# A change to a kernel

A Trainium2 kernel in raw Bass. Each change is traced through the code before it is run; then its result is given, and at the end why.

## The inputs

From the reference program:

~~~python
kernel_name = 'mk_flamingo_gated_d1_seqx_r4_d19e44'
~~~

The reference program's inputs, by name, type and shape:

~~~text
x: float32 [4, 512, 256]
ctx_768: float32 [4, 1024, 192]
g_xattn: float32 [1]
g_ffn: float32 [1]
L0_xattn_Wq: float32 [256, 256]
L0_xattn_bq: float32 [256]
L0_xattn_Wk: float32 [192, 256]
L0_xattn_bk: float32 [256]
L0_xattn_Wv: float32 [192, 256]
L0_xattn_bv: float32 [256]
L0_xattn_Wo: float32 [256, 256]
L0_xattn_bo: float32 [256]
L0_ffn_norm_weight: float32 [256]
L0_ffn_router_w: float32 [8, 256]
L0_ffn_sw1: float32 [256, 1024]
L0_ffn_sb1: float32 [1024]
L0_ffn_sw2: float32 [1024, 256]
L0_ffn_sb2: float32 [256]
L0_ffn_ew1: float32 [8, 256, 1024]
L0_ffn_eb1: float32 [8, 1024]
L0_ffn_ew2: float32 [8, 1024, 256]
L0_ffn_eb2: float32 [8, 256]
~~~

## The kernel

This version passes the check below. Parts that the changes do not touch are left out, as marked.

~~~python
from contextlib import ExitStack
import concourse.bass as bass
from concourse import mybir
ALU = mybir.AluOpType
ACT = mybir.ActivationFunctionType
AX = mybir.AxisListType
F32 = mybir.dt.float32
F32R = mybir.dt.float32r
BF16 = mybir.dt.bfloat16
I32 = mybir.dt.int32
U32 = mybir.dt.uint32
P = 128
# ... lines 13 to 19 left out
def flamingo_block(nc, x, ctx_kv, g_xattn, g_ffn, wq, bq, wk, bk, wv, bv, wo, bo,
                   norm_w, router_w, sw1, sb1, sw2, sb2, ew1, eb1, ew2, eb2, out):
    B, NQ, D = x.shape
    _, NK, CK = ctx_kv.shape
    E, _, H = ew1.shape
    HEADS, DH, BLK = 16, 16, 32
    PH = P // DH
# ... lines 27 to 30 left out
    KD = D // P
    CT = CK - P
    HM = H // P
    GROUPS = HEADS // 4
    CHUNK = 2 * P
# ... lines 36 to 38 left out
    LISTED = HALF + SLOTS
    CAP = B * NQ + CHUNK
    S, F, HF = "shared", "routed, two tiles of tokens", "routed, one tile of tokens"
# ... lines 42 to 46 left out
        kind, c = CHUNKS[i]
# ... lines 48 to 53 left out
        kind, j = ROUTED[s - 1]
# ... lines 55 to 61 left out
    DEEP = 7
    W_K, W_V, W_Q, W_O = range(4)
# ... lines 64 to 75 left out
    with ExitStack() as top:
        def sem(name):
            return top.enter_context(nc.semaphore(name))
        def sb(name, shape, dt=F32, scope=top):
# ... lines 80 to 82 left out
        wo_p = [sb(f"wo_p{i}", [P, KD, D], F32R) for i in range(2)]
        ident = sb("ident", [P, P])
        before = sb("before", [P, P])
        ones = sb("ones", [P, P])
        bo_bc = sb("bo_bc", [P, D])
        tanh_g = sb("tanh_g", [P, 2])
        g_bc = sb("g_bc", [P, 2])
        rw_t = sb("rw_t", [P, KD, E])
        bv_col = sb("bv_col", [P, KD])
# ... lines 92 to 106 left out
        one = ExitStack()
        raw = ExitStack()
        w_raw = sb("w_raw", [P, 4, 512], F32, raw)
# ... lines 110 to 119 left out
        bias_rows = sb("bias_rows", [P, P], F32, rows)
# ... lines 121 to 124 left out
        wq_p = [sb(f"wq_p{i}", [P, KD, D], F32R, qkv) for i in range(2)]
        wk_p = [sb(f"wk_p{i}", [P, 2, D], F32R, qkv) for i in range(2)]
        wv_p = [sb(f"wv_p{i}", [P, 2, D], F32R, qkv) for i in range(2)]
# ... lines 128 to 188 left out
        two = ExitStack()
        raw_0 = [sb(f"w{i}_raw0", [P, 2048], F32, two) for i in (1, 2)]
        h_p0 = [sb(f"h_p0{j}", [P, HM, CHUNK], F32R, two) for j in range(2)]
        w2_p01 = sb("w2_p01", [P, HM, D], F32R, two)
        h_p10 = sb("h_p10", [P, HM, CHUNK], F32R, two)
        xt_p0 = [sb(f"xt_p0{j}", [P, KD, CHUNK], F32R, two) for j in range(2)]
        w1_p0 = [sb(f"w1_p0{j}", [P, KD, H], F32R, two) for j in range(2)]
        w2_p00 = sb("w2_p00", [P, HM, D], F32R, two)
        h_p11 = sb("h_p11", [P, HM, CHUNK], F32R, two)
# ... lines 198 to 202 left out
        set_0 = dict(raw=raw_0, w1=w1_p0, w2=w2_p0)
        b1_sb = [sb(f"b1_sb{i}", [P, HM], F32, two) for i in range(3)]
# ... lines 205 to 220 left out
        set_1 = dict(raw=[sb(f"w{i}_raw1", [P, 2048], F32, two) for i in (1, 2)],
                     w1=[sb(f"w1_p1{j}", [P, KD, H], F32R, two) for j in range(2)],
                     w2=[sb(f"w2_p1{j}", [P, HM, D], F32R, two) for j in range(2)])
        sb("beside_after", [P, 320], F32, two)
        raw_2 = sb("w1_raw2", [P, 2048], F32, two)
        w1_raw = [raw[:, :].rearrange("p (k h) -> p k h", k=KD) for raw in (set_0["raw"][0], set_1["raw"][0], raw_2)]
        w2_raw = [w["raw"][1][:, :].rearrange("p (k d) -> p k d", k=HM) for w in (set_0, set_1)]
# ... lines 228 to 230 left out
        pv = top.enter_context(nc.psum_tensor("pv", [P, 512], F32))
        mb = top.enter_context(nc.psum_tensor("mb", [P, 512], F32))
        loaded_x = [sem(f"loaded_x{n}") for n in range(B)]
        loaded_w = [sem(f"loaded_w{i}") for i in range(3)]
        loaded_wo = sem("loaded_wo")
        loaded_bias = sem("loaded_bias")
# ... lines 237 to 242 stand in the diff
        max_done = sem("max_done")
        consts_set = sem("consts_set")
        sums_set = sem("sums_set")
        sums_done = sem("sums_done")
        w_split = sem("w_split")
        tanh_done = sem("tanh_done")
        dve_step = sem("dve_step")
        pool_step = sem("pool_step")
# ... lines 251 to 328 left out
        TX, TC, Q, K, V = range(5)
        PREP = []
        for n in range(B):
            PREP += [(n, TC, i) for i in range(4)]
            if n == 0:
                PREP += [(n, K, i) for i in range(4)] + [(n, V, i) for i in range(4)]
                continue
            if n == 1:
                PREP += [(0, TX, 0), (0, TX, 1), (1, K, 0), (1, K, 1), (0, Q, 0), (0, Q, 1)]
            else:
                PREP += [(n - 1, Q, 0), (n - 1, Q, 1), (n, K, 0), (n, K, 1)]
            if n < B - 1:
                PREP += [(n, K, 2), (n, K, 3), (n, V, 0), (n, V, 1), (n, TX, 0), (n, V, 2), (n, TX, 1), (n, V, 3)]
            else:
                PREP += [(n, TX, 0), (n, TX, 1), (n, K, 2), (n, K, 3), (n, Q, 0), (n, Q, 1),
                         (n, V, 0), (n, V, 1), (n, V, 2), (n, V, 3)]
        FILLS = len(PREP)
        STATS_AT = ((0, K, 0), (1, K, 0), (1, V, 2), (2, V, 0))
        STAGED = [(n, kind, j) for n, kind, j in PREP if kind in (Q, K)]
        STAGES = len(STAGED)
        BY_ACT = (TX, TC, Q, K)
# ... lines 350 to 356 stand in the diff
            return sum(not act_alone(k) for k in range(f + 1))
        def at(n, kind, j):
            return PREP.index((n, kind, j))
# ... lines 360 to 368 left out
        bias_bank = pv[:, :]
# ... lines 370 to 392 left out
        def result_of(i, t):
            if i == len(CHUNKS) - 1 and t == 1:
                return hbank(HM // 2 * i)[:, 0:D]
# ... lines 396 to 407 left out
        STEPS = ("h0 h1 h2 h3 r0 r1 r2 r3".split(), "h0 h1 r0 h2 r1 h3 r2 r3".split())
# ... lines 409 to 420 left out
        def _(sp):
            def load(dst, src, done):
                sp.dma_start(dst, src).then_inc(done, 16)
            load(ctx_raw[0][:, :, 0:CK], ctx_t[0], loaded_ctx[0])
            for i, w in ((W_K, wk), (W_V, wv)):
                load(w_raw[:, i, 0:D], w[0:P, :], loaded_w[i])
                for rows in (slice(0, CT), slice(CT, 2 * CT)):
                    load(w_raw[rows, i, D:2 * D], w[P:CK, :], loaded_w[i])
                if i == W_K:
                    load(x_sb[:, 0:QT, :], x_t[0], loaded_x[0])
            load(w_raw[:, W_Q, :].rearrange("p (k n) -> p k n", k=KD), wq.rearrange("(k p) n -> p k n", p=P), loaded_w[W_Q])
            load(ctx_raw[1][:, :, 0:CK], ctx_t[1], loaded_ctx[1])
            for n in range(1, B):
                load(x_sb[:, n * QT:(n + 1) * QT, :], x_t[n], loaded_x[n])
            wo_rows = wo.rearrange("(a k g i d) n -> g i a d k n", a=2, k=KD, g=2, i=2)
            for j in range(4):
# ... lines 437 to 442 stand in the diff
                rows, first = (q_rows, q_first) if kind == Q else (k_rows, k_first)
                cols = slice(half * 512, half * 512 + 512)
                for part in range(2):
                    if part == 0:
# ... lines 447 to 449 left out
                    src = stage_p[s % DEEP][part][:, :].bitcast(F32)
                    if n:
                        sp.dma_start(rows[n, part, m * P:(m + 1) * P, cols], src).then_inc(stage_out[s % DEEP], 16)
                        continue
                    for blk, parts in enumerate(PASSES):
                        if parts[kind == Q] == part:
                            sp.dma_start(first[m, blk].rearrange("d q n -> (d q) n")[:, cols],
                                         src).then_inc(stage_out[s % DEEP], 16)
            def stack_loads(n, h, done):
# ... lines 459 to 464 left out
                return [(stack[64 * a + DH * blk:64 * a + DH * blk + DH, pairs, :].bitcast(F32),
                         rows[n, part].rearrange("(a d pair) n -> a d pair n", a=2, d=DH)[a, :, pairs, :], done)
                        for blk, parts in enumerate(((0, 0), (0, 1), (1, 0))) for a in range(2)
                        for rows, stack, part in ((k_rows, k_stack, parts[0]), (q_rows, q_stack, parts[1]))]
            def load_stacks(n, h, done):
                for dst, src, done in stack_loads(n, h, done):
                    load(dst, src, done)
            def next_stacks(n, h):
                sp.wait_ge(scores_done, 2 * KT * ((n - 1) * GROUPS + 2 * h + 2))
                load_stacks(n, h, stack_in[h])
            written = STAGED.index((0, Q, KD - 1)) + 1
            first = stack_loads(0, 0, stack_in[0]) + stack_loads(0, 1, stack_in[1])
# ... lines 477 to 483 stand in the diff
                    for _ in range(min(3, len(first))):
                        load(*first.pop(0))
            for one_load in first:
                load(*one_load)
# ... lines 488 to 490 left out
            load(nw_bc[:, :], norm_w.rearrange("(a n) -> a n", a=1).to_broadcast([P, D]), loaded_nw)
# ... lines 492 to 538 left out
            def load_biases(s):
# ... lines 540 to 544 left out
                if s >= 3:
                    sp.wait_ge(relu_done, relus(HM // 2 * last_of(s - 3) + HM // 2 - 1))
                    sp.wait_ge(y_read, last_of(s - 3) + 1)
                sp.dma_start(b1_sb[s % 3][:, :], c1).then_inc(biases_in[s % 3], 16)
                sp.dma_start(b2_sb[s % 3][:, :], c2.to_broadcast([P, D])).then_inc(biases_in[s % 3], 16)
            def load_slot(j):
                at, tiles = listed(j + 1), tiles_of(AHEAD + j)
                row = sp.value_load(slot_row[0:1, at:at + 1], min_val=0, max_val=E * CAP - CHUNK)
# ... lines 553 to 564 left out
            for e in range(E):
                row = sp.value_load(pad_row[0:1, e:e + 1], min_val=0, max_val=E * CAP - CHUNK)
# ... lines 567 to 592 left out
            with sp.If(used > FULL):
                sp.wait_ge(y_read, len(CHUNKS))
                for k in range(LATE):
# ... lines 596 to 599 left out
                    row = sp.value_load(slot_row[0:1, j:j + 1], min_val=0, max_val=E * CAP - CHUNK)
                    load(w1_raw[0], ew1[bass.ds(e, 1)].rearrange("e d h -> (e d) h").rearrange("(k p) h -> p k h", p=P), late_in)
                    load(w2_raw[0], ew2[bass.ds(e, 1)].rearrange("e h d -> (e h) d").rearrange("(k p) d -> p k d", p=P), late_in)
                    load(b1_sb[0][:, :], b1_cols[1:E + 1][bass.ds(e, 1)].rearrange("e p m -> (e p) m"), late_in)
                    load(b2_sb[0][:, :], eb2[bass.ds(e, 1), :].to_broadcast([P, D]), late_in)
                    load(x_in[0][:, :, :], slot_x[bass.ds(row, CHUNK), :].rearrange("(t p) d -> p t d", p=P), late_in)
                sp.wait_ge(late_out, 32 * LATE)
                sp.wait_ge(combined, T)
                for c in range(2):
                    load(y_all[c][:, :, :], y_late[c * B * NQ:(c + 1) * B * NQ].rearrange("(t p) d -> p t d", p=P), late_back)
                for t in range(T):
                    sp.wait_ge(late_combined, t + 1)
                    load(out_t[t // QT, t % QT], x_sb[:, t, :], stored)
# ... lines 613 to 622 left out
        def _(pool):
            count = [0]
            def step(ins):
                count[0] += 1
                ins.then_inc(pool_step, 1)
                pool.wait_ge(pool_step, count[0])
            def rsqrt(which, src, eps):
                step(nc.gpsimd.tensor_scalar(ra[:, :], src, eps, None, ALU.add))
                step(nc.gpsimd.tensor_tensor(rs[:, which, :], ra[:, :], half_neg[:, :], ALU.pow))
                step(nc.gpsimd.tensor_tensor(rt[:, :], rs[:, which, :], rs[:, which, :], ALU.mult))
                step(nc.gpsimd.tensor_tensor(rt[:, :], rt[:, :], ra[:, :], ALU.mult))
                step(nc.gpsimd.tensor_scalar(rt[:, :], rt[:, :], -0.5, 1.5, ALU.mult, ALU.add))
                return nc.gpsimd.tensor_tensor(rs[:, which, :], rs[:, which, :], rt[:, :], ALU.mult)
            rounds = [0]
            def wait_stats():
                rounds[0] += 1
                pool.wait_ge(stats_done, rounds[0])
# ... lines 640 to 645 stand in the diff
                    last = nc.gpsimd.tensor_scalar(normed[:, n * QT + t, 0:D], x_sb[:, n * QT + t, :], mv[:, 0, t, 0:1],
                                                   rs[:, 0, t:t + 1], ALU.subtract, ALU.mult)
                    if t < tiles - 1:
                        step(last)
                last.then_inc(xn_done, 1)
            def norm_mlp(n):
                wait_stats()
                var = mv[:, 1, :, 1]
                step(nc.gpsimd.tensor_scalar(ms[:, :], var, LN_EPS, RMS_EPS, ALU.add, ALU.mult))
                step(nc.gpsimd.tensor_tensor(ms[:, :], ms[:, :], var, ALU.add))
                rsqrt(1, ms[:, :], 0.0).then_inc(rstd_done, 1)
                pool.wait_ge(rstd_done, rounds[0])
            step(nc.gpsimd.memset(ident[:, :], 0.0))
            nc.gpsimd.affine_select(out=ident[:, :], in_=ident[:, :], compare_op=ALU.not_equal,
# ... lines 660 to 669 stand in the diff
                nc.gpsimd.tensor_copy(raw[:, :, CK:2 * P], raw[:, :, P:CK]).then_inc(ctx_twice, 1)
            twice(0)
            step(nc.gpsimd.memset(zero_t[:, :], 0.0))
            step(nc.gpsimd.memset(before[:, :], 1.0))
# ... lines 674 to 677 left out
                                allow_small_or_imprecise_dtypes=True))
            step(nc.gpsimd.iota(iota_s[:, :], pattern=[[1, LISTED]], base=0, channel_multiplier=0,
                                allow_small_or_imprecise_dtypes=True))
            step(nc.gpsimd.iota(normed[:, :, D].bitcast(I32), pattern=[[P, T]], base=0, channel_multiplier=1))
# ... lines 682 to 692 stand in the diff
            for n in range(B):
                pool.wait_ge(xn_done, n + 1)
                at_rows = x_sb[:, n * QT:(n + 1) * QT, :]
                nc.gpsimd.tensor_tensor(at_rows, at_rows, bo_bc[:, :].unsqueeze(1).to_broadcast([P, QT, D]),
# ... lines 697 to 732 left out
            with pool.If(used > FULL):
# ... lines 734 to 742 left out
                for k in range(LATE):
                    pool.wait_ge(late_hi, 2 * (k + 1))
                    nc.gpsimd.tensor_tensor(w2_p[0][1][:, :, :], w2_raw[0], w2_p[0][0][:, :, :].bitcast(F32),
                                            ALU.subtract).then_inc(late_w2, 1)
                    pool.wait_ge(late_result, k + 1)
                    for t in range(2):
                        pool.indirect_dma_start(out=y_late, out_offset=bass.IndirectOffsetOnAxis(ap=y_row[0][:, t:t + 1], axis=0),
                                                in_=y_sb[0][:, t, :], in_offset=None).then_inc(late_out, 16)
                    pool.wait_ge(late_out, 32 * (k + 1))
            with pool.Else():
# ... lines 753 to 758 stand in the diff
                             (bias_rows[2 * KD:2 * KD + HM, :], sb1.rearrange("(m p) -> m p", p=P)),
# ... lines 760 to 770 stand in the diff
                if kind not in BY_ACT and not act_alone(f):
                    continue
                act.wait_ge(fill_done, f + 1)
                bank = prep_bank(f)
                if kind == V:
                    nc.scalar.activation(v_sb[n][:, 2 * j:2 * j + 2, :, 0:DH].rearrange("p t h d -> p (t h) d"),
                                         bank.rearrange("p (h d) -> p h d", d=DH), ACT.Copy).then_inc(act_read, 1)
                    continue
                if kind == TX:
# ... lines 780 to 782 left out
                elif kind == TC:
# ... lines 784 to 786 left out
                else:
# ... lines 788 to 791 left out
                    if s == SQUARE_W:
                        act.wait_ge(loaded_w[W_V], 48)
                        act.wait_ge(sums_set, 1)
                        nc.scalar.activation(junk[:, 0:512], w_raw[:, W_V, :], ACT.Square,
# ... lines 796 to 800 left out
                    if s == 0:
                        act.wait_ge(sums_set, 1)
# ... lines 803 to 806 left out
                if (kind, j) == (TC, 3):
                    if n == 0:
                        act.wait_ge(sums_set, 1)
                    raw = ctx_raw[n % 2][:, :, 0:CK]
                    nc.scalar.activation(raw, raw, ACT.Square, accum_out=sums[:, n:n + 1]).then_inc(sums_done, 1)
                    squares += 1
# ... lines 813 to 823 stand in the diff
                act.wait_ge(raw1_in[s % 3], 16 * (s // 3 + 1))
                if s >= 2:
                    act.wait_ge(h_done, HM // 2 * (last_of(s - 2) + 1))
# ... lines 827 to 846 left out
            def feed_forward():
                nc.scalar.activation(relu_set[:, :], half_neg[:, :], ACT.Relu)
                for i, (chunk, c) in enumerate(CHUNKS):
                    s = set_of(i)
                    act.wait_ge(biases_in[s % 3], 32 * (s // 3 + 1))
                    for q in range(HM // 2):
                        f = i * (HM // 2) + q
# ... lines 854 to 860 left out
                        if one_tile(i):
                            ms, src, copy = range(4 * (q - 2), 4 * (q - 2) + 4), quarters(f), turned(f)
                            high = h_p[i % 2][0][:, :, 0:P]
                        else:
                            ms, src, copy = range(2 * q, 2 * q + 2), hps(f), h_f[f % 2]
                            high = h_p[i % 2][0]
                        for m in ms:
                            last = nc.scalar.activation(copy[:, m % len(ms), :], src[:, m % len(ms), :], ACT.Relu,
                                                        bias=b1_sb[s % 3][:, m:m + 1])
                        for m in ms:
                            last = nc.scalar.activation(high[:, m, :], src[:, m % len(ms), :], ACT.Relu,
# ... lines 872 to 889 left out
            with act.If(used > FULL):
                for k in range(LATE):
                    act.wait_ge(late_in, 80 * (k + 1))
                    for part, raw in ((w1_p[0][0], w1_raw[0]), (w2_p[0][0], w2_raw[0])):
                        nc.scalar.activation(part[:, :, :], raw, ACT.Copy).then_inc(late_hi, 1)
# ... lines 895 to 905 left out
        def _(dve):
            v = nc.vector
            count = [0]
            def step(ins):
                count[0] += 1
                ins.then_inc(dve_step, 1)
                return count[0]
            def settle():
                dve.wait_ge(dve_step, count[0])
            def split(hi, lo, src):
                step(v.tensor_copy(hi, src))
                settle()
                return v.tensor_tensor(lo, src, hi.bitcast(F32), ALU.subtract)
# ... lines 919 to 974 left out
            def read_max(s):
                n, kind, j = STAGED[s]
                dst = q_max[:, n * KD + j:n * KD + j + 1] if kind == Q else k_max[:, n, j // 2, j % 2:j % 2 + 1]
                v.tensor_reduce(dst, stage_p[s % DEEP][0][:, :].bitcast(F32), AX.X, ALU.max,
                                apply_absolute_value=True).then_inc(max_done, 1)
            def check_ahead():
                dve.wait_ge(max_done, STAGES - KD)
                dve.wait_ge(sums_done, B + 2)
                dve.wait_ge(act_read, acts(at(B - 1, K, 3)))
# ... lines 984 to 986 left out
                shape = [P, B * KD, PH]
# ... lines 988 to 994 left out
            def check_parts():
# ... lines 996 to 998 left out
                v.tensor_tensor(bounds[:, 0:B * HEADS].rearrange("p (c q) -> p c q", q=PH), by_head[:, :, :],
                                q_max[:, :].unsqueeze(2).to_broadcast([P, B * KD, PH]), ALU.mult).then_inc(checks_done, 1)
# ... lines 1001 to 1007 left out
            def post(n, i):
                kind, t = POST[i]
                bank = filled()
                if kind == WO:
                    dve.wait_ge(bo_added, n + 1)
                    at_rows = x_sb[:, n * QT + 2 * t:n * QT + 2 * t + 2, :]
                    v.scalar_tensor_tensor(at_rows, bank[:, :].rearrange("p (t n) -> p t n", t=2), tanh_g[:, 0:1],
                                           at_rows, ALU.mult, ALU.add).then_inc(post_read, 1)
# ... lines 1016 to 1026 left out
                elif kind == LOGITS:
                    v.transpose(logits[:, :, :].rearrange("p t e -> p (t e)"), bank[:, 0:QT * BLK]).then_inc(post_read, 1)
# ... lines 1029 to 1056 left out
            def places(n, bank):
# ... lines 1058 to 1076 left out
                step(v.scalar_tensor_tensor(dest_f[:, :, :], e_all[:, :, rows], float(CAP), r_all[:, :, rows],
                                            ALU.mult, ALU.add))
# ... lines 1079 to 1081 left out
            def slot_counts():
                step(v.scalar_tensor_tensor(pad_f[:, :], iota_e[:, :], float(CAP), upto[:, QT, :], ALU.mult, ALU.add))
# ... lines 1084 to 1093 left out
                step(v.scalar_tensor_tensor(odds, fulls, -2.0, n_halves[:, :], ALU.mult, ALU.add))
                settle()
                src, dst = n_slots, scan
                for back in (1, 2, 4, 8):
                    out_ = first[:, 1:2 * E + 1] if back == 8 else dst[:, :]
                    step(v.tensor_copy(out_[:, 0:back], src[:, 0:back]))
                    step(v.tensor_tensor(out_[:, back:2 * E], src[:, back:2 * E], src[:, 0:2 * E - back], ALU.add))
                    settle()
                    src, dst = dst, scan_2 if dst is scan else scan
            def slots():
                step(v.tensor_scalar(skipped[:, :], first[:, E:E + 1], float(HALF), None, ALU.min))
                step(v.tensor_scalar(last_slot[:, :], first[:, 2 * E:2 * E + 1], -1.0, None, ALU.add))
                step(v.tensor_scalar(row_0[:, E:2 * E], iota_e[:, :], float(CAP // CHUNK), None, ALU.mult))
                step(v.scalar_tensor_tensor(row_0[:, 0:E], iota_e[:, :], float(CAP // CHUNK), fulls, ALU.mult, ALU.add))
                settle()
                step(v.tensor_tensor(n_used[:, :], first[:, 2 * E:2 * E + 1], skipped[:, :], ALU.subtract))
# ... lines 1110 to 1112 left out
                step(v.tensor_tensor(row_0[:, :], row_0[:, :], first[:, 0:2 * E], ALU.subtract))
                settle()
                shape = [P, LISTED, 2 * E - 1]
                step(v.tensor_tensor(row_step[:, :], row_0[:, 1:2 * E], row_0[:, 0:2 * E - 1], ALU.subtract))
                step(v.tensor_tensor(reached[:, :, :], slot_n[:, :].unsqueeze(2).to_broadcast(shape),
                                     first[:, 1:2 * E].unsqueeze(1).to_broadcast(shape), ALU.is_ge))
# ... lines 1119 to 1121 left out
                step(v.tensor_tensor(reached[:, :, :], reached[:, :, :],
                                     row_step[:, :].unsqueeze(1).to_broadcast(shape), ALU.mult))
                step(v.tensor_scalar(slot_wrap[:, :], slot_ef[:, :], float(E), float(-E), ALU.is_ge, ALU.mult))
# ... lines 1125 to 1131 left out
                step(v.tensor_scalar(slot_n[:, :], slot_n[:, :], float(CHUNK), None, ALU.mult))
                settle()
                v.tensor_copy(slot_row[:, :], slot_n[:, :]).then_inc(slots_done, 1)
            def norm_mlp(n):
                dve.wait_ge(rstd_done, stat_rounds[0])
                dve.wait_ge(loaded_nw, 16)
                for t in range(QT):
                    step(v.tensor_scalar(normed[:, n * QT + t, 0:D], x_sb[:, n * QT + t, :], mv[:, 1, t, 0:1],
                                         rs[:, 1, t:t + 1], ALU.subtract, ALU.mult))
                settle()
# ... lines 1142 to 1148 stand in the diff
                if (n, kind, j) == (0, K, 0):
                    dve.wait_ge(b1_read, 1)
# ... lines 1151 to 1179 stand in the diff
                    dve.wait_ge(rstd_done, 1)
                    for t in range(QT // 2, QT):
                        last = v.tensor_scalar(normed[:, t, 0:D], x_sb[:, t, :], mv[:, 0, t, 0:1], rs[:, 0, t:t + 1],
                                               ALU.subtract, ALU.mult)
# ... lines 1184 to 1201 left out
            def heads_out(g):
                k = g // 2
                step(v.reciprocal(r_sum[g % 2][:, :], o_q[g % 2][:, :, DH]))
                settle()
                step(v.tensor_tensor(on_q[k][:, :, g % 2, :], o_q[g % 2][:, :, 0:DH],
                                     r_sum[g % 2][:, :].unsqueeze(2).to_broadcast([P, NQ // BLK, DH]), ALU.mult))
                settle()
                if g % 2:
                    step(v.transpose(o_c[k][:, :], on_q[k][:, :, :, :].rearrange("p q g d -> p (q g d)")))
                    settle()
                    step(v.tensor_scalar(on_p[0][:, k, :], o_c[k][:, :], bv_col[:, k:k + 1], None, ALU.add))
                    settle()
                    v.scalar_tensor_tensor(on_p[1][:, k, :], o_c[k][:, :], bv_col[:, k:k + 1],
                                           on_p[0][:, k, :].bitcast(F32), ALU.add, ALU.subtract).then_inc(on_split, 1)
            def split_x(i):
# ... lines 1217 to 1223 left out
                if i >= 2:
                    dve.wait_ge(h_done, (i - 1) * HM // 2)
                src = bank[:, 0:KD * P * tiles].rearrange("p (k n) -> p k n", k=KD)
                split(xt_p[i % 2][0][:, :, 0:P * tiles], xt_p[i % 2][1][:, :, 0:P * tiles], src).then_inc(post_read, 1)
# ... lines 1228 to 1233 left out
            def w1_low(s):
                dve.wait_ge(w1_hi, s + 1)
                v.tensor_tensor(w1_p[s % 2][1][:, :, :], w1_raw[s % 3],
                                w1_p[s % 2][0][:, :, :].bitcast(F32), ALU.subtract).then_inc(w1_lo, 1)
            def w2_low(s):
                dve.wait_ge(w2_hi, s + 1)
                v.tensor_tensor(w2_p[s % 2][1][:, :, :], w2_raw[s % 2],
                                w2_p[s % 2][0][:, :, :].bitcast(F32), ALU.subtract).then_inc(w2_lo, 1)
# ... lines 1242 to 1261 left out
            def general_attention():
# ... lines 1263 to 1288 left out
                v.tensor_scalar(keep[:, 0:1], keep[:, 1:2], -1.0, 1.0, ALU.mult, ALU.add).then_inc(slow_num, 1)
                dve.wait_ge(slow_keep, 1)
                slowly(v.tensor_scalar(keep[:, 0:1], keep[:, 1:2], -1.0, 1.0, ALU.mult, ALU.add))
                for b in range(B):
                    for s in range(WS):
                        w = b * WS + s
                        for i in range(2):
# ... lines 1296 to 1307 left out
                            v.tensor_tensor(clip[i][:, :, :], clip[i][:, :, :], high[i][:, :, :],
                                            ALU.subtract).then_inc(slow_logits, 1)
# ... lines 1310 to 1347 left out
            def split_h(i, q):
                f = i * (HM // 2) + q
                dve.wait_ge(relu_done, relus(f))
                if one_tile(i):
                    hi, lo = (h_p[i % 2][k][:, 4 * (q - 2):4 * (q - 2) + 4, 0:P] for k in range(2))
                    src = turned(f)
                else:
                    hi, lo = (h_p[i % 2][k][:, 2 * q:2 * q + 2, :] for k in range(2))
                    src = h_f[f % 2][:, :, :]
                v.tensor_tensor(lo, src, hi.bitcast(F32), ALU.subtract).then_inc(h_split, 1)
# ... lines 1358 to 1361 left out
            def read_y(i):
# ... lines 1363 to 1373 left out
                else:
                    step(v.tensor_tensor(y_sb[i % 2][:, :, :], y, b2, ALU.add))
                    settle()
                    v.scalar_tensor_tensor(x_sb[:, 2 * c:2 * c + 2, :], y_sb[i % 2][:, :, :], tanh_g[:, 1:2],
                                           x_sb[:, 2 * c:2 * c + 2, :], ALU.mult, ALU.add).then_inc(y_read, 1)
                dve.wait_ge(y_read, i + 1)
            def base_last():
# ... lines 1381 to 1384 left out
                v.scalar_tensor_tensor(at_rows, b2_sb[s % 3][:, :].unsqueeze(1).to_broadcast([P, 2, D]), tanh_g[:, 1:2],
                                       at_rows, ALU.mult, ALU.add).then_inc(last_based, 1)
            def read_last():
# ... lines 1388 to 1390 left out
                for t, ready, count_, read in ((0, first_tile_done, 1, first_tile_read), (1, y_done, i + 1, y_read)):
                    dve.wait_ge(ready, count_)
                    v.scalar_tensor_tensor(x_sb[:, 2 * c + t, :], result_of(i, t), tanh_g[:, 1:2], x_sb[:, 2 * c + t, :],
                                           ALU.mult, ALU.add).then_inc(read, 1)
# ... lines 1395 to 1457 left out
            with dve.If(used > FULL):
                for k in range(LATE):
                    dve.wait_ge(late_in, 80 * (k + 1))
                    dve.wait_ge(late_hi, 2 * k + 1)
                    v.tensor_tensor(w1_p[0][1][:, :, :], w1_raw[0], w1_p[0][0][:, :, :].bitcast(F32),
                                    ALU.subtract).then_inc(late_w1, 1)
# ... lines 1464 to 1472 left out
                    v.tensor_tensor(y_sb[0][:, :, :], pv[:, :].rearrange("p (t n) -> p t n", t=2),
                                    b2_sb[0][:, :].unsqueeze(1).to_broadcast([P, 2, D]), ALU.add).then_inc(late_result, 1)
                dve.wait_ge(late_back, 32)
                for t in range(T):
# ... lines 1477 to 1479 left out
                    v.scalar_tensor_tensor(x_sb[:, t, :], y_all[1][:, t, :], w_top[:, t, 1:2],
                                           x_sb[:, t, :], ALU.mult, ALU.add).then_inc(late_combined, 1)
# ... lines 1482 to 1484 left out
        def _(pe):
# ... lines 1486 to 1502 left out
            def prep(f):
                n, kind, j = PREP[f]
                dst = prep_bank(f)
# ... lines 1506 to 1525 left out
                elif kind == Q:
                    pe.wait_ge(w_split, 3)
                    pe.wait_ge(dve_read, reads(at(n, TX, KD - 1)))
                    last = product(dst, lambda a, k: wq_p[a][:, k, j * P:(j + 1) * P], lambda a, k: xn_p[a][:, k, :])
                elif kind == K:
                    m, half = j % 2, j // 2
                    pe.wait_ge(w_split, 1)
                    pe.wait_ge(dve_read, reads(at(n, TC, 2 * half + 1)))
# ... lines 1534 to 1536 left out
                elif kind == V:
                    pe.wait_ge(w_split, 2)
                    for u in range(2):
                        kt = 2 * j + u
                        for i, (w, c) in enumerate(pairs_of(wv_p, slice(0, D), slice(kt * P, (kt + 1) * P))):
                            last = mm(dst[:, u * D:(u + 1) * D], c, w, start=(i == 0), stop=(i == 4))
                last.then_inc(fill_done, 1)
            def post(n, i):
                kind, t = POST[i]
                dst = bank()
                if kind == WO:
                    pe.wait_ge(on_split, KD * (n + 1))
                    for u in range(2):
                        cols = slice((2 * t + u) * P, (2 * t + u + 1) * P)
                        last = product(dst[:, u * D:(u + 1) * D], lambda a, k: on_p[a][:, k, cols],
                                       lambda a, k: wo_p[a][:, k, :])
                elif kind == TN:
                    pe.wait_ge(normed_done, n + 1)
                    for u in range(2):
                        for k in range(KD):
                            at = (u * KD + k) * P
                            last = nc.tensor.transpose(dst[:, at:at + P],
                                                       normed[:, n * QT + 2 * t + u, k * P:(k + 1) * P], ident[:, :])
                elif kind == PLACES:
                    pe.wait_ge(masks_done, n + 1)
                    m = mask_s[:, :, :].rearrange("p t e -> p (t e)")
                    mm(dst[:, 0:QT * E], before[:, :], m, start=True, stop=True)
                    last = mm(dst[:, QT * E:2 * QT * E], ones[:, :], m, start=True, stop=True)
                else:
                    pe.wait_ge(post_read, after(n, TN, 1))
                    for k in range(KD):
                        for j in range(P // BLK):
                            cols = slice(BLK * j, BLK * (j + 1))
                            last = mm(dst[BLK * j:BLK * j + E, 0:QT * BLK].rearrange("e (t c) -> e t c", c=BLK),
                                      rw_t[:, k, :], n_t[:, :, k, cols], start=(k == 0), stop=(k == KD - 1))
                last.then_inc(post_done, 1)
            def score(dst, i, a, g, kt):
                rows = slice(64 * a, 64 * a + ROWS)
                return mm(dst[:, a, :], k_stack[rows, 2 * g + i, kt * P:(kt + 1) * P],
# ... lines 1576 to 1595 left out
            def values(w, probs):
# ... lines 1597 to 1603 left out
                for j in range(4):
                    last = mm(pv[32 * j:32 * j + DH + 1, :], v_sb[b][:, kt, HEADS // 2 * (j % 2) + 2 * g + j // 2, :],
                              probs[w % len(probs)][j // 2][:, j % 2, :], start=(kt == 0), stop=(kt == KT - 1))
                last.then_inc(pv_done, 1)
# ... lines 1608 to 1616 stand in the diff
            last.then_inc(b1_read, 1)
            for f in range(4, FILLS):
                if f == 6:
                    pe.wait_ge(b1_read, 2)
                if PREP[f] == (B - 1, V, 3):
                    pe.wait_ge(checks_done, 2)
# ... lines 1623 to 1628 stand in the diff
                        pair_scores(u, scores_done)
            def turn_x(i):
                dst = bank()
                chunk, c = CHUNKS[i]
# ... lines 1633 to 1637 left out
                for k in range(KD):
                    for t in range(tiles):
                        src = (normed[:, 2 * c + t, k * P:(k + 1) * P] if chunk == S
                               else x_in[r % 2][:, t, k * P:(k + 1) * P])
                        at = (tiles * k + t) * P
                        last = nc.tensor.transpose(dst[:, at:at + P], src, ident[:, :])
# ... lines 1644 to 1685 left out
            def hidden(i, q):
                s = set_of(i)
                f = i * (HM // 2) + q
# ... lines 1689 to 1708 left out
            def results(i, e):
                s = set_of(i)
                if e == 0:
                    pe.wait_ge(w2_lo, s + 1)
                    pe.wait_ge(h_split, (i + 1) * HM // 2)
# ... lines 1714 to 1730 left out
            def feed_forward():
                for i in range(len(CHUNKS)):
                    for q in range(EIGHTHS):
# ... lines 1734 to 1738 left out
                        kind, part = STEPS[one_tile(i)][q]
# ... lines 1740 to 1797 left out
~~~

## The check

Each version is built for the chip and then run in the instruction-level simulator with its race detector on. The run must end, and the outputs must be finite and agree with the reference within bounds. A version can fail by a data race, a semaphore race, a deadlock, NaN or inf, wrong values, a read of memory that it has not written, or a refusal by the build. The simulator fills memory that was never written with NaN and refuses most reads of bytes that still belong to an earlier tile.

## Change 1, to the kernel above

~~~diff
--- before.py
+++ after.py
@@ -237,6 +237,9 @@
         bias_sorted = sem("bias_sorted")
         loaded_small = sem("loaded_small")
         loaded_nw = sem("loaded_nw")
+        loaded_bv = sem("loaded_bv")
+        wo_split = sem("wo_split")
+        w_zero = sem("w_zero")
         loaded_ctx = [sem(f"loaded_ctx{i}") for i in range(2)]
         ctx_twice = sem("ctx_twice")
         ident_set = sem("ident_set")
@@ -350,7 +353,8 @@
         CHECK_1, CHECK_2, SQUARE_W = (B - 1, Q, 0), (B - 1, V, 0), 3
         SUMS = B + 2 + STAGES - KD
         def act_alone(f):
-            return PREP[f][1] == V and PREP[f][2] % 2 == 1
+            n, kind, j = PREP[f]
+            return kind == V and (n < B - 1 or j < 2)
         def acts(f):
             return sum(PREP[k][1] in BY_ACT or act_alone(k) for k in range(f + 1))
         def reads(f):
@@ -437,6 +441,12 @@
                 for g in range(2):
                     at_p = BLK * j + DH * g
                     load(w_raw[at_p:at_p + DH, W_O, :].rearrange("p (k n) -> p k n", k=KD), wo_rows[g, j // 2, j % 2], loaded_wo)
+            bv_parts = bv.rearrange("(l k u h d) -> k h l u d", l=2, k=KD, u=2, h=2)
+            for k in range(KD):
+                for h in range(2):
+                    for i in range(2):
+                        at_p = 64 * h + BLK * i
+                        load(bv_col[at_p:at_p + BLK, k:k + 1], bv_parts[k, h, i].unsqueeze(2), loaded_bv)
             def write_rows(s):
                 n, kind, j = STAGED[s]
                 m, half = (j, 0) if kind == Q else (j % 2, j // 2)
@@ -477,7 +487,8 @@
             for s in range(STAGES):
                 write_rows(s)
                 if s == written + 1:
-                    sp.wait_ge(w_split, 4)
+                    sp.wait_ge(w_split, 3)
+                    sp.wait_ge(wo_split, 1)
                     for i in range(DEEP):
                         sp.wait_ge(stage_out[i], outs(i, written))
                 if s > written:
@@ -640,6 +651,8 @@
             def norm_x(n):
                 wait_stats()
                 rsqrt(0, mv[:, 0, :, 1], LN_EPS).then_inc(rstd_done, 1)
+                if n == 0:
+                    twice(1)
                 pool.wait_ge(rstd_done, rounds[0])
                 tiles = QT if n else QT // 2
                 for t in range(tiles):
@@ -660,10 +673,8 @@
                                     fill=1.0, base=0, pattern=[[-1, P]], channel_multiplier=1).then_inc(ident_set, 1)
             step(nc.gpsimd.memset(half_neg[:, :], -0.5))
             nc.gpsimd.memset(sums[:, :], 0.0).then_inc(sums_set, 1)
-            def row(v):
-                return v.rearrange("(a n) -> a n", a=1).to_broadcast([P, v.shape[0]])
-            for dst, src in ((bo_bc[:, :], row(bo)), (g_bc[:, 0:1], row(g_xattn)), (g_bc[:, 1:2], row(g_ffn))):
-                pool.dma_start(dst, src).then_inc(loaded_small, 16)
+            step(nc.gpsimd.memset(wk_p[1][CT:P, 1, :].bitcast(F32), 0.0))
+            nc.gpsimd.memset(wv_p[1][CT:P, 1, :].bitcast(F32), 0.0).then_inc(w_zero, 1)
             def twice(n):
                 pool.wait_ge(loaded_ctx[n % 2], 16 * (n // 2 + 1))
                 raw = ctx_raw[n % 2]
@@ -682,11 +693,18 @@
             for v in v_sb:
                 step(nc.gpsimd.memset(v[:, :, :, DH:DH + 1], 1.0))
             pool.nop().then_inc(consts_set, 1)
-            twice(1)
+            def split_wo():
+                pool.wait_ge(loaded_wo, 16 * 8)
+                raw = w_raw[:, W_O, :].rearrange("p (k n) -> p k n", k=KD)
+                step(nc.gpsimd.tensor_copy(wo_p[0][:, :, :], raw))
+                nc.gpsimd.tensor_tensor(wo_p[1][:, :, :], raw, wo_p[0][:, :, :].bitcast(F32),
+                                        ALU.subtract).then_inc(wo_split, 1)
             for n in range(B):
                 norm_x(n)
                 if n + 2 < B:
                     twice(n + 2)
+                if n == 0:
+                    split_wo()
             pool.wait_ge(flag_done, 1)
             pool.wait_ge(tanh_done, 1)
             step(nc.gpsimd.tensor_scalar(bo_bc[:, :], bo_bc[:, :], tanh_g[:, 0:1], None, ALU.mult))
@@ -753,6 +771,8 @@
                 pass
         @block.scalar
         def _(act):
+            def row(v):
+                return v.rearrange("(a n) -> a n", a=1).to_broadcast([P, v.shape[0]])
             nb = HM * (E + 1)
             for dst, src in ((qk_rows[0:KD, :], bq.rearrange("(k p) -> k p", p=P)),
                              (qk_rows[KD:2 * KD, :], bk.rearrange("(k p) -> k p", p=P)),
@@ -760,11 +780,9 @@
                              (bias_rows[2 * KD + HM:2 * KD + nb, :], eb1.rearrange("e (m p) -> (e m) p", p=P)),
                              (rw_rows[:, :], router_w)):
                 act.dma_start(dst, src).then_inc(loaded_bias, 16)
-            bv_parts = bv.rearrange("(l k u h d) -> k h l u d", l=2, k=KD, u=2, h=2)
-            for k in range(KD):
-                for h in range(2):
-                    act.dma_start(bias_rows[2 * KD + nb + k:2 * KD + nb + k + 1, 64 * h:64 * h + 64], bv_parts[k, h]
-                                  ).then_inc(loaded_bias, 16)
+            for dst, src in ((bo_bc[:, :], row(bo)),
+                             (g_bc[:, 0:1], row(g_xattn)), (g_bc[:, 1:2], row(g_ffn))):
+                act.dma_start(dst, src).then_inc(loaded_small, 16)
             s = 0
             squares = 0
             for f, (n, kind, j) in enumerate(PREP):
@@ -813,11 +831,12 @@
                     if n + 2 < B:
                         act.wait_ge(sums_done, squares)
                         act.dma_start(raw, ctx_t[n + 2]).then_inc(loaded_ctx[n % 2], 16)
-                if (n, kind, j) == (0, TX, 1):
-                    act.wait_ge(loaded_small, 16 * 3)
+                if (n, kind, j) == (B - 2, K, 0):
+                    act.wait_ge(loaded_bv, 16 * 8)
                     nc.scalar.activation(junk[:, 512:512 + KD], bv_col[:, :], ACT.Square,
                                          accum_out=sums[:, B + 1:B + 2]).then_inc(sums_done, 1)
                     squares += 1
+            act.wait_ge(loaded_small, 16 * 3)
             nc.scalar.activation(tanh_g[:, :], g_bc[:, :], ACT.Tanh).then_inc(tanh_done, 1)
             act.wait_ge(b1_out, 16)
             def w1_high(s):
@@ -1142,7 +1161,7 @@
                 at_rows = normed[:, n * QT:(n + 1) * QT, 0:D]
                 v.tensor_tensor(at_rows, at_rows, nw_bc[:, :].unsqueeze(1).to_broadcast([P, QT, D]),
                                 ALU.mult).then_inc(normed_done, 1)
-            SPLIT_AT = {(0, TC, 0): (W_K, wk_p), (0, K, 0): (W_V, wv_p), (0, V, 1): (W_Q, wq_p), (1, TC, 0): (W_O, wo_p)}
+            SPLIT_AT = {(0, TC, 0): (W_K, wk_p), (0, K, 0): (W_V, wv_p), (0, V, 1): (W_Q, wq_p)}
             dve.wait_ge(ident_set, 1)
             step(v.tensor_reduce(head_of[:, :], ident[:, :].rearrange("p (d q) -> p q d", q=PH), AX.X, ALU.add))
             for f, (n, kind, j) in enumerate(PREP):
@@ -1151,29 +1170,35 @@
                     nb = HM * (E + 1)
                     step(v.tensor_copy(b1_all[:, :, :], bias_bank[:, 2 * KD:2 * KD + nb].rearrange("p (s m) -> p s m", s=E + 1)))
                     step(v.tensor_copy(qk_col[:, :], bias_bank[:, 0:2 * KD]))
-                    step(v.tensor_copy(bv_col[:, :], bias_bank[:, 2 * KD + nb:3 * KD + nb]))
                     v.tensor_copy(rw_t[:, :, :], bias_bank[:, P:P + KD * E].rearrange("p (k e) -> p k e", k=KD)
                                   ).then_inc(b1_read, 1)
                 if (n, kind, j) in STATS_AT:
                     ln_x_stats(STATS_AT.index((n, kind, j)))
                 if (n, kind, j) in SPLIT_AT:
                     i, w = SPLIT_AT[n, kind, j]
-                    if i == W_O:
-                        dve.wait_ge(loaded_wo, 16 * 8)
+                    dve.wait_ge(loaded_w[i], 16 if i == W_Q else 48)
+                    if i in (W_K, W_Q):
+                        raw = w_raw[:, i, :].rearrange("p (k m q d) -> p k m d q", k=KD, d=DH, q=PH)
+                        hi, lo = (part[:, :, :].rearrange("p k (m d q) -> p k m d q", d=DH, q=PH) for part in w)
                     else:
-                        dve.wait_ge(loaded_w[i], 16 if i == W_Q else 48)
-                    if i in (W_K, W_Q):
-                        raw = w_raw[:, i, :].rearrange("p (c q d) -> p c d q", d=DH, q=PH)
-                        last = split(*[part[:, :, :].rearrange("p k (m d q) -> p (k m) d q", d=DH, q=PH) for part in w], raw)
+                        raw = w_raw[:, i, :].rearrange("p (k n) -> p k n", k=KD)
+                        hi, lo = (part[:, :, :] for part in w)
+                    if i == W_Q:
+                        for k in range(KD):
+                            step(v.tensor_copy(hi[:, k], raw[:, k]))
+                        settle()
+                        for k in range(KD):
+                            last = v.tensor_tensor(lo[:, k], raw[:, k], hi[:, k].bitcast(F32), ALU.subtract)
                     else:
-                        last = split(w[0][:, :, :], w[1][:, :, :], w_raw[:, i, :].rearrange("p (k n) -> p k n", k=2))
-                    if i in (W_K, W_V):
-                        step(last)
+                        dve.wait_ge(w_zero, 1)
+                        for k in range(KD):
+                            step(v.tensor_copy(hi[:, k], raw[:, k]))
                         settle()
-                        last = v.tensor_scalar(w[1][CT:P, 1, :], w[0][CT:P, 1, :].bitcast(F32), 0.0, None, ALU.mult)
+                        step(v.tensor_tensor(lo[:, 0], raw[:, 0], hi[:, 0].bitcast(F32), ALU.subtract))
+                        last = v.tensor_tensor(lo[0:CT, 1], raw[0:CT, 1], hi[0:CT, 1].bitcast(F32), ALU.subtract)
                     last.then_inc(w_split, 1)
                 if (n, kind, j) == (0, TC, 0):
-                    dve.wait_ge(loaded_bias, 16 * 9)
+                    dve.wait_ge(loaded_bias, 80)
                     v.tensor_copy(bias_rows[0:2 * KD, :].rearrange("k (d q) -> k d q", q=PH),
                                   qk_rows[:, :].rearrange("k (q d) -> k d q", q=PH)).then_inc(bias_sorted, 1)
                 if (n, kind, j) == (0, V, 0):
@@ -1608,9 +1633,9 @@
             pe.wait_ge(ident_set, 1)
             for f in range(4):
                 prep(f)
-            pe.wait_ge(loaded_bias, 16 * 9)
+            pe.wait_ge(loaded_bias, 80)
             pe.wait_ge(bias_sorted, 1)
-            nrows = HM * (E + 1) + 3 * KD
+            nrows = HM * (E + 1) + 2 * KD
             nc.tensor.transpose(bias_bank[:, 0:nrows], bias_rows[0:nrows, :], ident[0:nrows, 0:nrows])
             for k in range(KD):
                 last = nc.tensor.transpose(bias_bank[:, P + k * E:P + (k + 1) * E], rw_rows[:, k * P:(k + 1) * P], ident[0:E, 0:E])
@@ -1623,6 +1648,7 @@
                 prep(f)
                 if PREP[f] == (B - 1, V, 1):
                     pe.wait_ge(consts_set, 1)
+                    pe.wait_ge(wo_split, 1)
                     pe.wait_ge(checks_done, 1)
                     mm(mb[0:1, 0:CHECKS], ones[:, 0:1], bounds[:, :], start=True, stop=True).then_inc(checks_sum, 1)
                     for u in range(3):
~~~

### Trace

1. The hunks, in order.
- Three new semaphores: `loaded_bv`, `wo_split`, `w_zero`.
- `act_alone` changes which V fills ScalarE reads alone. It feeds `acts` and `reads`.
- SP loads `bv_col` directly, with increments on `loaded_bv`.
- The SP wait `w_split` 4 becomes `w_split` 3 plus `wo_split` 1.
- Pool: `twice(1)` moves into `norm_x(0)`.
- Pool: the small loads leave. Memsets of `wk_p[1][CT:P, 1, :]` and `wv_p[1][CT:P, 1, :]` arrive and signal `w_zero`.
- Pool: `split_wo` writes `wo_p` and runs after `norm_x(0)`.
- ACT: the `bv` loads into `bias_rows` go, and the `loaded_small` loads arrive.
- ACT: the `bv_col` Square moves to `(B - 2, K, 0)`. The `loaded_small` wait moves before Tanh.
- DVE: `W_O` leaves `SPLIT_AT`, the `bv_col` copy goes, the split runs per `k`, and the `loaded_bias` wait becomes 80.
- PE: `loaded_bias` 80, `nrows` smaller by KD, and a wait on `wo_split`.

2. Sizes. HEADS·DH = 256 = D, so KD = 2 and PH = 8. The wait `loaded_w[i], 48` matches three loads, two of them on `slice(0, CT)` and `slice(CT, 2 * CT)`. The old `split` read all 128 partitions of `w_raw[:, i, :]` and passed, so those two slices cover 128 partitions and CT = 64. `STATS_AT` has four entries and `ln_x_stats` takes the index, so B = 4.

3. Counts on DMA semaphores. The ACT list holds bq, bk, sb1, eb1 and router_w, which gives 5·16 = 80. The old constant was 16·9 = 5 + KD·2 loads, which agrees. `loaded_bv` gets 2·2·2 = 8 loads, or 128, and the wait is `16 * 8`. `loaded_small` gets 3 loads against `16 * 3`. Each wait is for the full total, so no partial count can meet it.

4. Does `bv_col` keep its layout? Before, row k, columns 64h..64h+63 held `bv_parts[k, h]` in order (l, u, d), and the transpose put the element at partition 64h + 32l + 16u + d. Now `at_p = 64 * h + BLK * i` with i = l, and 32 elements (u, d) land on 32 partitions of column k. For k=0, h=0, i=0 that is partitions 0–31; for k=1, h=1, i=1 it is 96–127. The mapping is identical. The source has shape [2,16,1] and the destination [32,1], with equal element counts; the Trainium skill does not say whether the builder balances such shapes.

5. Who orders the reads of `bv_col`? ACT waits on `loaded_bv` before the Square at (2, K, 0). DVE reads it in `heads_out` with no wait of its own. However, `check_ahead` has `dve.wait_ge(sums_done, B + 2)`. The increments before that point are four context Squares, the `W_V` Square and the `bv_col` Square, six in all. `heads_out` belongs to attention, which follows PE's wait on `checks_done`. The chain runs loads, ACT wait, Square, `sums_done`, DVE. The Square now comes after the `act.wait_ge(sums_done, squares)` lines for n = 0 and 1, and `squares` follows ACT's program order.

6. The `act_alone` change. For n < 3 every V fill is ACT's alone, and for n = 3 fills j = 0 and 1 are; (3,V,2) and (3,V,3) go to DVE. PE's printed waits use `reads(at(n, TX, ..))` and `reads(at(n, TC, ..))`, which are computed from the same function. The bank-release waits in `prep` and DVE's skip test are left out. In the DVE loop, `SPLIT_AT`, `STATS_AT` and the `(0, V, 0)` block stand ahead of the fill read. (0,V,1) was already ACT-alone and its split ran. The block `(0, V, 0)` follows those blocks directly, with only the `bias_sorted` block between.

7. Is there a cycle from moving `twice(1)`? It now follows `wait_stats()` round 1, which DVE gives at (0,K,0). That depends on `b1_read` and the fills (0,TC,·), which need only `twice(0)`. PE needs `twice(1)` at (1,TC,1), which is later. `loaded_ctx[1]` is loaded early by SP without waits. `twice(1)` touches `ctx_raw[1]`, not `rs`, and `pool.wait_ge(rstd_done, ..)` still precedes the normalisation. The order of increments on `ctx_twice` stays 0, 1, 2, 3.

8. Is there a cycle through `wo_split`? SP waits at s = written + 1. `STAGED` begins with (0,K,0..3), (1,K,0), (1,K,1), (0,Q,0), (0,Q,1), so written = 8 and the wait falls at s = 9. Pool reaches `split_wo` after `norm_x(0)` and `twice(2)`. `twice(2)` needs `loaded_ctx[0]` at 32, which ACT issues after (0,TC,3). `loaded_wo` is issued before any `write_rows`. None of these depends on SP past s = 9. The stack loads after that wait may reuse `w_raw` bytes; `w_split` 3 covers the K, V and Q splits and `wo_split` covers Pool's last read. The `SQUARE_W` read at s = 3 is unchanged.

9. The readers of `wo_p`. PE waits on `wo_split` at (B−1,V,1), inside the fill loop, and the WO products come later in PE's stream. On Pool, `step` puts a semaphore wait between the copy and the subtract, as the Trainium skill's GPSIMD Engine Reference requires between dependent Pool instructions. All operands are in SBUF.

10. The K and V split. `hi[:, k]` is [P, m=2, d=16, q=8], three free dimensions. Both `k` copies cover 128 partitions and `settle()` follows. `lo[:, 0]` covers all partitions. `lo[0:CT, 1]` covers partitions 0–63, with both inputs starting at partition 0. Partitions 64–127 of k = 1 come from the memsets, which give the same zero as the old multiply by 0.0. The first memset is stepped and the second increments `w_zero`; DVE waits on it before signalling `w_split`, so PE's reads are ordered. The stepped `lo[:, 0]` has no `settle()`, but `last` follows it on the same queue. The Trainium skill's PSUM page gives VectorE's queue as strict FIFO, and the two outputs are disjoint.

11. `tanh_g` and `bo_bc`. Tanh now follows `act.wait_ge(loaded_small, 16 * 3)`, and Pool waits on `tanh_done` before it scales `bo_bc`, so the load is covered through that chain. `nrows` = nb + 4 covers exactly the rows written, and of the transposed `bias_rows` DVE copies `0:2 * KD + nb`.

12. Operand types. `wk_p[1]` and `wv_p[1]` are declared F32R and are matmul operands. In the printed code, DVE and ACT write such parts under their F32R name, and `.bitcast(F32)` appears on reads. The new memsets write through `.bitcast(F32)`, so part of a float32r matmul input now has a float32 producer. `split_wo` makes Pool write F32R with `tensor_copy`; Pool already writes `w2_p[0][1]` with a subtract, but no copy into F32R is printed for Pool. The Trainium skill's DMA page states that a float32r destination counts as a cast, so the two types are distinct to the build. It does not state a rule for engine producers of a matmul input. The old code avoided a memset here and produced the zeros with an F32R-typed multiply.

13. Weighing. The counts, cycles and orderings of steps 3 to 11 close on printed lines, and the values match the old layout. No race, deadlock or wrong value follows from the printed code. Two open points concern legality at build time: the float32-typed memset into an F32R operand (step 12) and the `bv_col` DMA shape (step 4). Neither rests on a stated rule, so neither is a finding. The riskiest new access for ordering is Pool's read of `w_raw[:, W_O, :]` against SP's later stack loads, closed by `sp.wait_ge(wo_split, 1)`. The forecast is a pass, with a refusal by the build as the main alternative.

Verdict before the run: it passes the check (chance of passing: 57 in 100).

### Result

The version failed with a data race.

~~~text
RaceCondition: Serialization hazard (Pool instruction with Q7 core 4 writing SBUF partitions 64-79 then Pool instruction with Q7 core 0 writing SBUF partitions 64-79): the earlier instruction is Pool instruction #9 and engine Pool is only synchronized with Pool instructions through #8 when the current instruction issues; two Q7 cores both reading, or both writing, the same 16 SBUF partitions at the same time can corrupt data and hang the Pool engine (seen on trn2 hardware). Make the Pool engine wait for the earlier instruction's completion before it issues the current one.
Earlier instruction:
I-2536 :  PL Memset wait:S[pool_step]>=2 out=[dt.float32@sums_set:[[30, 128], [1, 30]]] mode=Const constant=0  update:S[sums_set]++1
Current instruction:
I-2537 :  PL Memset out=[dt.float32@wk_p1_set+33024:[[512, 64], [1, 256]]] mode=Const constant=0  update:S[pool_step]++1
~~~

## Trying a fix

The message pairs Pool instruction #9, the memset of `sums` on 128 partitions, with the following memset of `wk_p[1][CT:P, 1, :]` on 64. Pool counts its Q7 cores from the operand's start partition: core 4 writes partitions 64-79 for `sums`, core 0 writes them for `wk_p[1]`. Increasing `sums_set` does not hold Pool back; `step` on the new memset waits only afterwards. The added partition-64 memset set this off.

The same slip stands at its other end. The `wv_p[1]` memset increments `w_zero` without a Pool wait, and the copy in `twice(0)` has likely the full partition range; its wait is for a DMA. Pool must wait for `sums_set` before the pair and `w_zero` after it. Waiting there keeps the new zeroing and both semaphores, with no reordering.

~~~diff
--- before.py
+++ after.py
@@ -674,6 +674,8 @@
             step(nc.gpsimd.memset(half_neg[:, :], -0.5))
             nc.gpsimd.memset(sums[:, :], 0.0).then_inc(sums_set, 1)
+            pool.wait_ge(sums_set, 1)
             step(nc.gpsimd.memset(wk_p[1][CT:P, 1, :].bitcast(F32), 0.0))
             nc.gpsimd.memset(wv_p[1][CT:P, 1, :].bitcast(F32), 0.0).then_inc(w_zero, 1)
+            pool.wait_ge(w_zero, 1)
             def twice(n):
                 pool.wait_ge(loaded_ctx[n % 2], 16 * (n // 2 + 1))
~~~

Each wait is met by the Pool instruction directly before it, so neither can deadlock and no count changes. The first orders core 4's write before core 0's; `step` already separates the two shifted memsets, and the second wait separates the last of them from the copy in `twice(0)`. What remains is a second fault hidden by the early stop, most likely in the left-out bank waits, the moved `bv_col` loads or the reuse of `w_raw`; a pass is more likely. Chance of passing: 82 in 100.

The patched version passed the check.

The run confirms that the two waits together clear the reported fault and that no other failure follows; it does not test either wait alone, and the patched version was not run on a chip. The patch cures the fault. That the `twice(0)` copy has the full partition range rests on left-out lines. Given up is the overlap of neighbouring Pool instructions across cores.

## Why change 1 failed

The rule comes from the message: two Q7 cores must not both write, or both read, the same 16 partitions at once, even in different tensors. The `sums` memset also stands without a Pool wait in the original kernel. There the next compute instruction was the `twice(0)` copy, likely over all partitions, so each core kept the same partitions. The message reports that the hazard was seen on trn2; a chip run was not made.

The trace in hindsight. Step 10 stopped short: "The first memset is stepped and the second increments `w_zero`; DVE waits on it". It followed the new memsets forward to their readers only. No step visited the Pool instructions on either side of them, although the hunk prints the `sums` memset directly before a memset on `CT:P`, and step 2 had already found CT = 64. No step asked whether Pool instructions on different tensors need ordering. Step 9 cited the page that says consecutive Pool instructions are no barrier between cores, but applied it only to `split_wo`, and overstated it there: the page asks for a wait where a different core wrote the partitions read, while the copy and the subtract both cover all partitions from 0.

Step 13's "No race, deadlock or wrong value follows" is false as to the race, and the access it called riskiest for ordering was not the one that failed. Its claim that steps 3 to 11 "close on printed lines" is also too strong, since step 6 itself says that the bank-release waits and DVE's skip test are left out. The two open points, the float32 memset into an F32R operand (step 12) and the `bv_col` DMA shape (step 4), both stand in the patched version, so the build accepts them. The counts 80, 128 and written = 8 hold. Step 10's shape [P, m=2, d=16, q=8] is right for K only; for V, `hi[:, k]` is [P, 256].

To carry over. When a change adds or moves a Pool compute instruction, check it against the earlier ones whose completion Pool has not yet waited for, and against the later ones up to the next such wait. Where two start at different partitions and both write, or both read, overlapping partitions, Pool needs a wait on the earlier one's completion before it issues the later one, even if the tensors differ. The same wait is needed where one reads bytes that a different core wrote in the other.
